# A change to a kernel

A Trainium2 kernel in raw Bass. Each change is traced through the code before it is run; then its result is given, and at the end why.

## The inputs

From the reference program:

~~~python
kernel_name = 'mk_prb_d2_jaxref_r8_3b51f5'
~~~

The reference program's inputs, by name, type and shape:

~~~text
L0_attn_x: float32 [1, 2048, 128]
L0_attn_gamma: float32 [128]
L0_attn_w_q: float32 [128, 1024]
L0_attn_w_kv: float32 [128, 2048]
L0_attn_null_kv: float32 [16, 4, 64]
L0_attn_q_scale: float32 [64]
L0_attn_k_scale: float32 [64]
L0_attn_w_out: float32 [1024, 128]
L0_ffn_ln_g: float32 [128]
L0_ffn_ln_b: float32 [128]
L0_ffn_Wr: float32 [128, 7]
L0_ffn_W1: float32 [7, 128, 512]
L0_ffn_W3: float32 [7, 128, 512]
L0_ffn_W2: float32 [7, 512, 128]
L0_ffn_W1s: float32 [128, 512]
L0_ffn_W3s: float32 [128, 512]
L0_ffn_W2s: float32 [512, 128]
L1_attn_W_q: float32 [128, 128]
L1_attn_b_q: float32 [128]
L1_attn_W_k: float32 [128, 128]
L1_attn_b_k: float32 [128]
L1_attn_W_v: float32 [128, 128]
L1_attn_b_v: float32 [128]
L1_attn_W_o: float32 [128, 128]
L1_attn_b_o: float32 [128]
L1_ffn_Wg: float32 [128, 8]
L1_ffn_W1: float32 [8, 128, 512]
L1_ffn_b1: float32 [8, 512]
L1_ffn_W2: float32 [8, 512, 128]
L1_ffn_b2: float32 [8, 128]
~~~

## The kernel

This version passes the check below. Parts that the changes do not touch are left out, as marked.

~~~python
from contextlib import ExitStack
from dataclasses import dataclass
import numpy as np
import concourse.bass as bass
from concourse import mybir
ALU = mybir.AluOpType
ACT = mybir.ActivationFunctionType
F32 = mybir.dt.float32
F16 = mybir.dt.float16
BF16 = mybir.dt.bfloat16
U32 = mybir.dt.uint32
I32 = mybir.dt.int32
# ... lines 13 to 17 left out
QW = 512
NQB = T // QW
# ... lines 20 to 36 left out
NULLS = 2
# ... lines 38 to 44 left out
PARTS = 3
# ... lines 46 to 51 left out
    def link(ins):
        count[0] += 1
        ins.then_inc(sem, 1)
        eng.wait_ge(sem, count[0])
    return link
CHUNKS = [(qt, c, QW * c, min(QW * (c + 1), P * (qt + 1))) for qt in range(NT) for c in range(qt // TPQ + 1)]
NCH = len(CHUNKS)
def spread(items, first, last, slots):
    out = [[] for _ in range(slots)]
    n = last - first + 1
    for k, it in enumerate(items):
        out[first + k * n // len(items)].append(it)
    return out
def spread_weighed(items, costs, first, last, room):
    out = [[] for _ in room]
    total, have = sum(costs), sum(room[first:last + 1])
    slot, used, limit = first, 0, room[first]
    for item, cost in zip(items, costs):
        used += cost
        while slot < last and (used - cost / 2) / total > limit / have:
            slot += 1
            limit += room[slot]
        out[slot].append(item)
    return out
class Memory:
    pass
def layer_norm(link, dve, src, dst, cen, sq, col, last, var_ready, rstd_ready, turn):
# ... lines 79 to 84 left out
    dve.tensor_scalar(col[:, 3, :], col[:, 2, :], 1.0 / D, EPS, ALU.mult, ALU.add).then_inc(var_ready, 1)
    dve.wait_ge(rstd_ready, turn)
    last(dve.tensor_tensor(dst, cen, col[:, 4, :].unsqueeze(2).to_broadcast(wide), ALU.mult))
def pick_top(link, dve, logits, best, eq, cand, first, mask, expert_less):
# ... lines 89 to 92 left out
    link(dve.tensor_tensor(cand, cand, expert_less, ALU.add))
    link(dve.tensor_reduce(first, cand, AX_X, ALU.min))
    link(dve.tensor_scalar(first, first, 100.0, None, ALU.add))
    link(dve.tensor_tensor(mask, expert_less, first.unsqueeze(2).to_broadcast(wide), ALU.is_equal))
def prepare(nc, mem, layer, dram):
    routed = E - 1 if layer == 0 else E
    capacity = CAP0 if layer == 0 else CAP1
    with ExitStack() as ctx:
        def sb(name, shape, dt=F32):
            return ctx.enter_context(nc.sbuf_tensor(f"{name}_{layer}", shape, dt))
        def sem(name):
            return ctx.enter_context(nc.semaphore(f"{name}_{layer}"))
# ... lines 105 to 120 left out
        before = sb("before", [P, 2 * NT, E])
# ... lines 122 to 124 left out
        pair = sb("pair", [P, 2, NT])
# ... lines 126 to 205 left out
        def _(dve):
# ... lines 207 to 244 left out
            for n in range(NQB):
                cols = slice(QW * n, QW * n + QW)
                dve.wait_ge(tiles_turned, TPQ * n + TPQ)
                if layer == 0:
                    dve.wait_ge(act_read, n + 1)
                    dve.tensor_scalar(mem.hT[:, cols], turned[n][:, :], vecs[:, 1:2], vecs[:, 2:3],
                                      ALU.mult, ALU.add).then_inc(hT_ready, 1)
# ... lines 252 to 261 left out
            link(dve.tensor_tensor(logits2[:, :, :], logits2[:, :, :], logits[:, :, :], ALU.add))
# ... lines 263 to 271 left out
            if layer == 0:
                link(dve.tensor_scalar(den, ediff, 1.0, None, ALU.add))
                link(dve.reciprocal(pair[:, 0, :], den))
                link(dve.tensor_tensor(pair[:, 1, :], ediff, pair[:, 0, :], ALU.mult))
            else:
                link(dve.reduce_sum(den, soft[:, :, :], AX_X))
                link(dve.reciprocal(pair[:, 0, :], den))
                link(dve.tensor_tensor(pair[:, 1, :], ediff, pair[:, 0, :], ALU.mult))
                link(dve.tensor_tensor(inv, pair[:, 0, :], pair[:, 1, :], ALU.add))
                link(dve.tensor_scalar(inv, inv, 1e-9, None, ALU.add))
                link(dve.reciprocal(inv, inv))
                link(dve.tensor_tensor(pair[:, :, :], pair[:, :, :], inv.unsqueeze(1).to_broadcast([P, 2, NT]), ALU.mult))
            dve.wait_ge(counted, 2)
            link(dve.tensor_copy(total[:, :, :], ps_tot[:, :].rearrange("p (t e) -> p t e", e=E)))
            for e in range(E):
                link(dve.tensor_tensor_scan(before[:, :, e], ones_row[:, :], total[:, :, e], 0.0, ALU.mult, ALU.add))
# ... lines 288 to 290 left out
            link(dve.tensor_tensor(pos_t, before[:, :, :], ps_cnt[:, :].rearrange("p (t e) -> p t e", e=E), ALU.add))
# ... lines 292 to 295 left out
            link(dve.tensor_scalar(keep, place, float(capacity), None, ALU.is_lt))
            chosen = small[:, 12:14, :].rearrange("p k t -> p (k t)")
            for k, first in enumerate((first1, first2)):
                link(dve.tensor_scalar(small[:, 12 + k, :], first, 100.0, float(capacity), ALU.add, ALU.mult))
            link(dve.tensor_tensor(slot, chosen, place, ALU.add))
            link(dve.tensor_tensor(slot, slot, keep, ALU.mult))
            link(dve.tensor_copy(mem.slot_from[layer][:, :], slot))
            link(dve.tensor_scalar(place, keep, -1.0, 1.0, ALU.mult, ALU.add))
            link(dve.tensor_tensor(place, place, spare[:, :], ALU.mult))
            link(dve.tensor_tensor(slot, slot, place, ALU.add))
            link(dve.tensor_copy(mem.slot_to[layer][:, :], slot))
            pair_t = pair[:, :, :].rearrange("p k t -> p (k t)")
            link(dve.tensor_tensor(mem.weights[layer][:, :], pair_t, keep, ALU.mult))
            if layer == 1:
                link(dve.tensor_tensor(pos_t, mask_t, mem.weights[layer][:, :].unsqueeze(2).to_broadcast([P, 2 * NT, E]), ALU.mult))
                link(dve.tensor_tensor(gates[:, :, :], pos[:, 0, :, :], pos[:, 1, :, :], ALU.add))
# ... lines 312 to 314 left out
                link(dve.tensor_tensor(mem.acc[:, :, :], mem.acc[:, :, :],
                                       b_o[:, :].unsqueeze(1).to_broadcast([P, NT, D]), ALU.add))
                for n in range(NQB):
                    dve.wait_ge(bias_ready, n + 1)
                    acc = mem.acc[:, TPQ * n:TPQ * n + TPQ, :].rearrange("p t d -> p (t d)")
                    link(dve.tensor_tensor(acc, acc, turned[n][:, :], ALU.add))
# ... lines 321 to 384 left out
def combine(dve, mem, layer, back, gathered, combined, part=0, parts=1):
    dve.wait_ge(gathered, 16 * CHOICES)
    for c in range(CHOICES * part // parts, CHOICES * (part + 1) // parts):
# ... lines 388 to 390 left out
        dve.scalar_tensor_tensor(out=mem.acc[:, t, :], in0=back[:, c, :], scalar=mem.weights[layer][:, c:c + 1],
                                 in1=mem.acc[:, t, :], op0=ALU.mult, op1=ALU.add).then_inc(combined, 1)
    dve.wait_ge(combined, CHOICES * (part + 1) // parts)
def experts(nc, mem, layer, dram, beside=None):
    with ExitStack() as ctx:
        def sb(name, shape, dt=F32):
            return ctx.enter_context(nc.sbuf_tensor(f"f_{name}_{layer}", shape, dt))
        def sem(name):
            return ctx.enter_context(nc.semaphore(f"f_{name}_{layer}"))
        def banks(name, n):
            return [ctx.enter_context(nc.psum_tensor(f"f_{name}{k}_{layer}", [P, QW], F32)) for k in range(n)]
# ... lines 402 to 574 left out
        def _(act):
            def unit(k, b, w, f, done, n):
                act.wait_ge(up_done, done)
# ... lines 578 to 598 left out
        def _(dve):
            def gate_unit(b, w, f, done):
                dve.wait_ge(act_done, done)
                dve.tensor_tensor(hidden[:, b, f, 0:w], act_out[:, f % 2, 0:w], ps_b[f % 2][:, 0:w],
                                  ALU.mult).then_inc(hidden_ready, 1)
            def turn_x(g, b):
                dve.wait_ge(turned, g + 1)
                if gated:
                    dve.tensor_scalar(x_t[b][:, 0:width], ps_x[b][:, 0:width], mem.vecs[:, 1:2], mem.vecs[:, 2:3],
                                      ALU.mult, ALU.add).then_inc(x_ready, 1)
                else:
                    dve.tensor_copy(x_t[b][:, 0:width], ps_x[b][:, 0:width]).then_inc(x_ready, 1)
            def take(b, done, before):
                dve.wait_ge(down_done, done)
# ... lines 613 to 617 left out
            def add_shared(q):
                dve.wait_ge(down_done, q + 1)
                acc = mem.acc[:, TPQ * q:TPQ * q + TPQ, :].rearrange("p t d -> p (t d)")
                dve.tensor_tensor(acc, ps_y[q % 2][:, :], acc, ALU.add).then_inc(y_read, 1)
# ... lines 622 to 638 left out
            if beside:
                beside.clear(dve)
            dve.memset(result[0][:, 0, 0:1], 0.0).then_inc(y_read, 2)
            dve.memset(result[0][:, 0, 1:2], 0.0).then_inc(stored[0], row_dmas)
            dve.memset(result[1][:, 0, 0:1], 0.0).then_inc(stored[1], row_dmas)
            for q in range(shared):
                for f in range(FC):
                    gate_unit(q % 2, QW, f, FC * q + f + 1)
                    if f == FC - 1 and q > 0:
                        add_shared(q - 1)
            if gated:
                add_shared(NQB - 1)
            turn_x(0, 0)
            run(dve, step)
SLOTS0 = [(qb, kb) for qb in range(NQB) for kb in range(TPQ * qb + TPQ)]
NS0 = len(SLOTS0)
KT0 = NT + 1
ENDS0 = [SLOTS0.index((qb, TPQ * qb + TPQ - 1)) for qb in range(NQB)]
LATE0 = [c for c in range(NCH) if CHUNKS[c][0] >= NT - TPQ]
EARLY0 = [[c for c in range(NCH) if CHUNKS[c][0] // TPQ == qb] for qb in range(NQB - 1)]
QK_UNITS0 = NT // 2
V_UNITS0 = (KT0 + TPQ - 1) // TPQ
WINDOW = 32
WPC = QW // WINDOW
NW = NULLS + T // WINDOW
TAB_W = KT0 + NQB * NW
NPROB = 4
RING0 = 3
PAIR_LOADS0 = 4
# ... lines 668 to 687 stand in the diff
SPREAD_AT0 = {(end + 5) % NS0: qb for qb, end in enumerate(ENDS0)}
SCALE_AT0 = {(end + 6) % NS0: qb for qb, end in enumerate(ENDS0)}
OUT_AT0 = {(end + 7) % NS0: qb for qb, end in enumerate(ENDS0)}
TAIL0 = 8
@dataclass
class Unit:
    kind: str
    what: tuple
    at: int
    num: int
    acts: bool
    nth: int
    free: tuple
class Ring0:
    def __init__(self, last=None):
        self.at, self.counts = 0, [0, 0]
        self.last = list(last or [None] * RING0)
    def put(self, kind, what, acts=False):
        bank = self.at % RING0
        unit = Unit(kind, what, self.at, sum(self.counts), acts, self.counts[acts], self.last[bank])
        self.last[bank] = (acts, unit.nth)
        self.at += 1
        self.counts[acts] += 1
        return unit
    def skip(self):
        self.at += 1
    def carried(self):
        assert self.at % RING0 == 0
        return [(acts, nth - self.counts[acts]) for acts, nth in self.last]
# ... lines 717 to 723 left out
def mask_queries(pe, mem, blocks):
    for h in range(2):
        lo, last = P // 2 * h, []
        for a in range(2):
            select, mask = mask_half(mem, a, h, lo, P)
            last.append(pe.matmul(blocks[a][:, lo:P], select, mask, start=False, stop=h == 1))
# ... lines 730 to 738 left out
def prologue0():
    ring = Ring0()
    out = [ring.put("qk", (0, u), True) for u in range(QK_UNITS0)]
    out += [ring.put("v", (0, u), True) for u in range(V_UNITS0)]
    out += [ring.put("trans", (0, k, g)) for g in range(NQB) for k in range(2)]
    out += [ring.put("nulls", (0, a)) for a in range(2)]
    for qb in range(NQB - 1):
        for n, c in enumerate(EARLY0[qb]):
            out += [ring.put("max", (0, a, c)) for a in range(2)]
            if n == 2 and qb > 0:
                out.append(ring.put("turn", (0, qb - 1)))
    while ring.at % RING0:
        ring.skip()
    return out, ring
def is_born(x, qb, first):
    return not (first and x == 0) if qb == NQB - 1 else x < 2
def slots0(first, last):
    ring = Ring0(CARRIED0[0] if first else CARRIED0[1])
    out = []
    total = 2 * NS0 + (TAIL0 if last else 0)
    def ahead_of_sums(n):
        x, s = divmod(n, NS0)
        tail = x == 2
        more = not tail and not (last and x == 1)
        one = []
        if not tail:
            if more and s == NULLS_AT0:
                one += [ring.put("nulls", (x + 1, a)) for a in range(2)]
            for which, c in MAX_AT0[s]:
                if which == "late" or more:
                    one += [ring.put("max", ((x + (which == "early")), a, c)) for a in range(2)]
        if s in TURN_AT0 and not tail:
            ahead, qb = TURN_AT0[s]
            if more or not ahead:
                one.append(ring.put("turn", (x + ahead, qb)))
        if s in DEN_AT0 and not is_born(x, DEN_AT0[s], first):
            ring.skip()
        elif s in DEN_AT0:
            one.append(ring.put("den", (x, DEN_AT0[s]), True))
        return one
    def behind_sums(n):
        x, s = divmod(n, NS0)
# ... lines 781 to 798 stand in the diff
        out.append((n + 1, *divmod(n + 1, NS0), ones[1], twos))
    while ring.at % RING0:
        ring.skip()
    return out, ring
CARRIED0 = [prologue0()[1].carried(), None]
CARRIED0[1] = slots0(True, False)[1].carried()
assert slots0(False, False)[1].carried() == CARRIED0[1]
BASE0 = prologue0()[1], slots0(True, False)[1], slots0(False, False)[1]
def base0(i):
    pro, one, mid = [(sum(b.counts), *b.counts) for b in BASE0]
    if isinstance(i, int) and i == 0:
        return pro
    return tuple(i * m + (p + f - m) for p, f, m in zip(pro, one, mid))
def place0(kind, what, first, last):
    for _, _, _, one, two in slots0(first, last)[0]:
        for unit in one + two:
            if unit.kind == kind and unit.what == what:
                return unit
def first_col0(qb, kb):
    return max(P * (kb - TPQ * qb) - NULLS, 0)
def attention0(nc, mem, dram):
    with ExitStack() as ctx:
        def sb(name, shape, dt=F32):
            return ctx.enter_context(nc.sbuf_tensor(f"a0_{name}", shape, dt))
        def sem(name):
            return ctx.enter_context(nc.semaphore(f"a0_{name}"))
        w_qkv, w_loaded = mem.w_qkv, mem.w_loaded
        w_out = [sb(f"w_out{x}", [P, D]) for x in range(2)]
        raw = sb("raw", [P, NT, 2 * P])
        sq = sb("sq", [P, 2, TPQ, 2 * P])
        ssq = sb("ssq", [P, NT * 4])
        rnorm = sb("rnorm", [P, NT * 4])
        newton = sb("newton", [P, 2, NT * 4])
# ... lines 832 to 856 left out
        ring = [ctx.enter_context(nc.psum_tensor(f"a0_ring{k}", [P, QW], F32)) for k in range(RING0)]
# ... lines 858 to 881 left out
        ss_done = sem("ss_done")
# ... lines 883 to 887 left out
        def bank_of(unit):
            return ring[unit.at % RING0]
# ... lines 890 to 894 left out
        def _(sp):
            def load_pair(x, pair):
                for a in range(2):
                    sp.dma_start(table[x][:, a, :], flat(dram["head_table"][bass.ds(2 * pair + a, 1), :, :])).then_inc(pair_loaded[x], 16)
                for dst, src in ((k_hi, mem.null_hi), (k_lo, mem.null_lo)):
                    sp.dma_start(dst[x][:, 0:NULLS].unsqueeze(1), src[:, bass.ds(pair, 1), :]).then_inc(pair_loaded[x], 16)
            def load_out(x, pair):
                sp.dma_start(w_out[x][:, :], flat(dram["w_out"][bass.ds(pair, 1), :, :])).then_inc(wo_loaded[x], 16)
            def load_nulls(x, pair):
                sp.dma_start(values[x][0:NULLS, 0, :, :].rearrange("n a d -> n (a d)"),
                             flat(dram["null_v"][bass.ds(pair, 1), :, :])).then_inc(null_loaded[x], 16)
# ... lines 906 to 921 left out
            def step(i, first=False, last=False):
                full, base_v, base_a = base0(i)
                for n, x, s, one, two in slots0(first, last)[0]:
                    more = x == 0 or (x == 1 and not last)
                    if s == 0 and more:
                        if not (first and x == 0):
                            sp.wait_ge(exp_done, i * (2 * NS0) + NS0 * x)
# ... lines 929 to 933 left out
                    for unit in one + two:
                        if unit.kind == "turn":
                            sp.wait_ge(done_v, base_v + unit.nth + 1)
                            turn_row(unit.what[0] % 2, unit.what[1])
                        if unit.kind == "den":
                            sp.wait_ge(done_a, base_a + unit.nth + 1)
                            turn_den()
                        if unit.kind == "v" and unit.what[1] == 0:
                            sp.wait_ge(done_a, base_a + unit.nth + 1)
                            load_nulls(unit.what[0] % 2, 2 * i + x + 1)
                        if unit.kind == "v" and unit.what[1] == V_UNITS0 - 1 and not last:
                            sp.wait_ge(ring_full, full + unit.num + 1)
                            sp.dma_start(w_qkv[:, :], flat(dram["w_qkv"][bass.ds(2 * i + x + 2, 1), :, :])).then_inc(w_loaded, 16)
                    if s == TAIL0 and more:
                        if not (first and x == 0):
                            sp.wait_ge(ring_full, full + place0("out", (x, NQB - 1), first, last).num + 1)
# ... lines 950 to 958 left out
            for unit in prologue0()[0]:
                if unit.kind == "turn":
                    sp.wait_ge(done_v, unit.nth + 1)
                    turn_row(*unit.what)
                if unit.kind == "v" and unit.what[1] == 0:
                    sp.wait_ge(done_a, unit.nth + 1)
                    load_nulls(0, 0)
                if unit.kind == "v" and unit.what[1] == V_UNITS0 - 1:
# ... lines 967 to 973 left out
        def _(pe):
            def free(unit, base):
                if unit.free is not None:
                    acts, nth = unit.free
                    pe.wait_ge(done_a if acts else done_v, base[1 + acts] + nth + 1)
            def put(unit, base, pair, i):
                kind, what, bank = unit.kind, unit.what, bank_of(unit)
                free(unit, base)
                if kind == "nulls":
                    x, a = what
                    if a == 0:
                        loads = 1 if i is None else i + 1 + x // 2
                        pe.wait_ge(pair_loaded[x % 2], loads * (16 * PAIR_LOADS0))
                        pe.wait_ge(hi_done, pair * (2 * NQB) + 2 * NQB)
# ... lines 988 to 991 left out
                elif kind == "max":
# ... lines 993 to 1000 left out
                    if diag:
                        other = ring[(unit.at - 1) % RING0]
                        first_mm, mm = mask_queries(pe, mem, (other[:, hi - lo - P:hi - lo], bank[:, hi - lo - P:hi - lo]))
                        first_mm.then_inc(ring_full, 1)
                elif kind == "qk":
                    u = what[1]
                    if u == 0:
                        pe.wait_ge(w_loaded, 16 * pair + 16)
# ... lines 1009 to 1018 left out
                elif kind == "trans":
                    _, k, g = what
                    pe.wait_ge(qn_done, pair * NQB + g + 1)
                    for j in range(TPQ):
                        mm = pe.transpose(bank[:, P * j:P * j + P], raw[:, TPQ * g + j, P * k:P * k + P], mem.ident[:, :])
                elif kind == "turn":
                    pe.wait_ge(neg_ready, pair * NQB + what[1] + 1)
                    mm = pe.transpose(bank[:, :].bitcast(F16)[0:2 * TPQ, 0:P], neg_max[:, :], mem.ident_h[:, :])
                elif kind == "den":
                    x, qb = what
                    end = ENDS0[qb]
                    pe.wait_ge(added, i * (2 * NS0) + NS0 * x + end + 1 - (NS0 if qb == NQB - 1 else 0))
                    pe.wait_ge(exp_done, i * (2 * NS0) + NS0 * x + end + 1 - (NS0 if qb == NQB - 1 else 0))
# ... lines 1032 to 1050 left out
            def scores(x, s):
# ... lines 1052 to 1065 left out
                def masked(at, skip, wide):
                    blocks = [st[:, a, at:at + wide] for a in range(2)]
                    return mask_keys(pe, mem, blocks, P + skip, P + skip + wide)
                mm = products(kb, c0, slice(QW * qb + c0, QW * qb + QW), r >= 0)
                if r >= 0:
                    skip = NULLS if r == 0 else 0
                    mm = masked(c0, skip, P - skip)
# ... lines 1073 to 1088 left out
            def step(i, first=False, last=False):
                base = base0(i)
                begun = i * (2 * NS0)
                for n, x, s, one, two in slots0(first, last)[0]:
                    for unit in one:
                        put(unit, base, 2 * i + unit.what[0], i)
                    if n % 2 == 0 and x < 2:
                        if s == 0:
                            pe.wait_ge(null_loaded[x], 16 * i + 16)
                        for m in (n, n + 1):
                            if SLOTS0[m % NS0][1] == 0:
                                pe.wait_ge(row_loaded[SLOTS0[m % NS0][0]], 64 * i + 32 * x + 32)
                            if m >= 2 or not first:
                                pe.wait_ge(exp_done, begun + m - 1)
                            scores(x, m % NS0)
                    if n % 2 == 1:
                        for m in (n - 3, n - 2):
                            if (m < 0 and first) or m >= 2 * NS0:
                                continue
                            px, ps = divmod(m, NS0)
# ... lines 1109 to 1112 left out
                    for unit in two:
                        put(unit, base, 2 * i + unit.what[0], i)
            pe.wait_ge(zeroed, ZEROED0)
            pe.wait_ge(halves_loaded, 16 * HALF_LOADS0)
            for unit in prologue0()[0]:
                put(unit, (0, 0, 0), 0, None)
# ... lines 1119 to 1123 left out
        def _(act):
# ... lines 1125 to 1129 left out
            def take(unit, base, count=0):
                kind, what, bank = unit.kind, unit.what, bank_of(unit)
                act.wait_ge(ring_full, base[0] + unit.num + 1)
                if kind == "qk":
                    u = what[1]
                    act.activation(raw[:, 2 * u:2 * u + 2, :].rearrange("p t c -> p (t c)"), bank[:, :], ACT.Copy).then_inc(done_a, 1)
                elif kind == "v":
                    x, u = what[0] % 2, what[1]
                    tiles = slice(TPQ * u, min(TPQ * u + TPQ, KT0))
                    rows = slice(0, P if u < V_UNITS0 - 1 else NULLS)
# ... lines 1140 to 1146 left out
                elif kind == "trans":
# ... lines 1148 to 1151 left out
            def squares(pair, g, taken):
                act.wait_ge(done_a, taken)
                if not (isinstance(pair, int) and pair == 0 and g < 2):
                    act.wait_ge(ss_done, pair * NQB + g - 1)
                act.activation(sq[:, g % 2, :, :], raw[:, TPQ * g:TPQ * g + TPQ, :], ACT.Square).then_inc(sq_done, 1)
            def step(i, first=False, last=False):
                base = base0(i)
                for n, x, s, one, two in slots0(first, last)[0]:
                    slots = i * (2 * NS0) + n
                    more = x == 0 or (x == 1 and not last)
                    if s in TAKE_AT0 and is_born(x, TAKE_AT0[s], first):
                        take_out(TAKE_AT0[s], slots - 2, i * (2 * NQB) + outs_before(x, TAKE_AT0[s]))
                    if x < 2:
                        qb, kb = SLOTS0[s]
                        c0, r = first_col0(qb, kb), kb - TPQ * qb
                        act.wait_ge(st_full, slots + 1)
                        if n >= NPROB or not first:
                            act.wait_ge(pv_done, slots - NPROB + 1)
                            act.wait_ge(added, slots - NPROB + 1)
                        for a in range(2):
                            at = r + TPQ * (NQB - 1)
                            e = act.activation(prob[:, s % NPROB, a, c0:QW], ps_st[s % 2][:, a, c0:QW], ACT.Exp,
                                               bias=table[x][:, a, at:at + 1])
                            if r == TPQ - 1:
                                e = act.activation(prob[:, s % NPROB, a, 0:NULLS], ps_st[s % 2][:, a, 0:NULLS], ACT.Exp,
                                                   bias=table[x][:, a, at + 1:at + 2])
                        e.then_inc(exp_done, 1)
                    for unit in one + two:
                        if unit.kind == "den":
# ... lines 1181 to 1190 stand in the diff
                    take(unit, (0, 0, 0))
                    if unit.kind == "qk" and unit.what[1] % 2 == 1:
                        squares(0, unit.what[1] // 2, unit.nth + 1)
            step(0, first=True)
            with act.Fori(1, PAIRS // 2 - 1) as i:
                step(i)
            step(PAIRS // 2 - 1, last=True)
        @block.gpsimd
        def _(pool):
            def add(i, n, x, s, first, last):
                qb, kb = SLOTS0[s]
                r, c0 = kb - TPQ * qb, first_col0(qb, kb)
                slots = i * (2 * NS0) + n
                into = prob_sum[:, qb % 2, :, :]
                here = prob[:, s % NPROB, :, :]
                if kb == 0 or r == TPQ - 1:
                    return
                pool.wait_ge(exp_done, slots + 1)
                if kb == 1:
                    if qb >= 2 or x == 1 or not first:
                        pool.wait_ge(pv_done, slots - s + ENDS0[(qb + 2) % NQB] + 1 - (NS0 if qb < 2 else 0))
                    before = prob[:, (s - 1) % NPROB, :, :]
                    if c0 > 0:
                        pool.tensor_tensor(into[:, :, 0:c0], before[:, :, 0:c0],
                                           ones[:, 0:1].unsqueeze(1).to_broadcast([P, 2, c0]), ALU.mult)
                    pool.tensor_tensor(into[:, :, c0:QW], before[:, :, c0:QW], here[:, :, c0:QW],
                                       ALU.add).then_inc(added, 2)
                else:
                    pool.wait_ge(added, slots)
                    pool.tensor_tensor(into[:, :, c0:QW], into[:, :, c0:QW], here[:, :, c0:QW],
                                       ALU.add).then_inc(added, 2 if r == TPQ - 2 else 1)
            def step(i, first=False, last=False):
                for n in range(2 * NS0):
                    add(i, n, n // NS0, n % NS0, first, last)
# ... lines 1225 to 1241 left out
            for k in range(2):
                pool.wait_ge(combined, k + 2)
                pool.tensor_tensor(mem.acc[:, :, :], mem.acc[:, :, :], back[k][:, :, :], ALU.add).then_inc(combined, 1)
# ... lines 1245 to 1249 left out
        def _(dve):
            def take(unit, base, pair, i):
# ... lines 1252 to 1259 left out
                    qt, n, lo, hi = CHUNKS[c]
                    at, count = NULLS + WPC * n, (hi - lo) // WINDOW
                    dve.reduce_max(maxima[:, qt // TPQ, a, qt % TPQ, at:at + count],
                                   bank[:, 0:hi - lo].rearrange("p (w k) -> p w k", k=WINDOW), AX_X).then_inc(done_v, 1)
                elif kind == "trans":
                    x, k, g = what
                    (hi, lo), at = (((q_hi, q_lo), 0), ((k_hi, k_lo), NULLS))[k]
                    cols = slice(at + QW * g, at + QW * g + QW)
                    dve.wait_ge(hi_done, pair * (2 * NQB) + 2 * g + k + 1)
                    dve.scalar_tensor_tensor(out=lo[x % 2][:, cols], in0=bank[:, :], scalar=mem.scales[:, k:k + 1],
                                             in1=hi[x % 2][:, cols], op0=ALU.mult, op1=ALU.subtract).then_inc(done_v, 1)
                elif kind == "turn":
                    qb = what[1]
                    if not (isinstance(pair, int) and pair == 0 and qb < 2):
                        dve.wait_ge(row_loaded[(qb + 2) % NQB], 32 * pair + (32 if qb >= 2 else 0))
                    dve.tensor_copy(max_row[qb % 2][:, :], bank[:, :].bitcast(F16)[0:2 * TPQ, 0:P]).then_inc(done_v, 1)
                elif kind == "out":
                    qb = what[1]
                    acc = mem.acc[:, TPQ * qb:TPQ * qb + TPQ, :].rearrange("p t d -> p (t d)")
                    dve.tensor_tensor(acc, bank[:, :], acc, ALU.add).then_inc(done_v, 1)
            def negate(x, qb, pair, done):
                dve.wait_ge(done_v, done)
                count = NULLS + WPC * (qb + 1)
                at = KT0 + NW * qb
                lift = table[x][:, :, at:at + count].unsqueeze(2).to_broadcast([P, 2, TPQ, count])
                dve.tensor_tensor(level[:, :, :, 0:count], maxima[:, qb, :, :, 0:count], lift, ALU.add).then_inc(neg_step, 1)
                dve.wait_ge(neg_step, pair * NQB + qb + 1)
                dve.reduce_max(neg_max[:, :], level[:, :, :, 0:count].rearrange("p a j n -> p (a j) n"), AX_X,
                               negate=True).then_inc(neg_ready, 1)
            def sums(pair, g):
# ... lines 1290 to 1309 stand in the diff
                                                  op0=ALU.add, op1=ALU.mult))
            def normalise(pair, g):
                rows = raw[:, TPQ * g:TPQ * g + TPQ, :].rearrange("p t (g d) -> p t g d", d=DH0)
                r = rnorm[:, 4 * TPQ * g:4 * TPQ * (g + 1)].rearrange("p (t g) -> p t g", g=4)
                dve.tensor_tensor(rows, rows, r.unsqueeze(3).to_broadcast([P, TPQ, 4, DH0]), ALU.mult).then_inc(qn_done, 1)
            def invert(count):
                dve.wait_ge(den_turned, 32 * count + 32)
                dve.reciprocal(rden_rows[:, :], den_rows[:, :]).then_inc(inverted, 1)
            def scale_out(qb, count):
                dve.wait_ge(rden_loaded, 32 * count + 32)
                dve.wait_ge(ot_read, count + 1)
                dve.tensor_tensor(out_t[:, :], out_raw[qb % 2][:, :], rden[:, :], ALU.mult).then_inc(scaled, 1)
            def step(i, first=False, last=False):
                base = base0(i)
                for n, x, s, one, two in slots0(first, last)[0]:
                    slots = i * (2 * NS0) + n
                    more = x == 0 or (x == 1 and not last)
                    if s in INVERT_AT0 and is_born(x, INVERT_AT0[s], first):
                        invert(i * (2 * NQB) + outs_before(x, INVERT_AT0[s]))
                    if s in SCALE_AT0 and is_born(x, SCALE_AT0[s], first):
                        scale_out(SCALE_AT0[s], i * (2 * NQB) + outs_before(x, SCALE_AT0[s]))
                    for unit in one:
                        if not unit.acts:
                            take(unit, base, 2 * i + unit.what[0], i)
                    if s in NEG_AT0 and x < 2:
                        ahead, qb = NEG_AT0[s]
                        if more or not ahead:
                            top = max(u.nth for u in one if u.kind == "max")
                            negate((x + ahead) % 2, qb, 2 * i + x + ahead, base[1] + top + 1)
                    for unit in two:
                        if not unit.acts:
# ... lines 1341 to 1358 stand in the diff
            for unit in prologue0()[0]:
                if not unit.acts:
                    take(unit, (0, 0, 0), 0, 0)
                    if unit.kind == "max" and unit.what[1] == 1:
                        for qb in range(NQB - 1):
                            if unit.what[2] == EARLY0[qb][-1]:
                                negate(0, qb, 0, unit.nth + 1)
            step(0, first=True)
            with dve.Fori(1, PAIRS // 2 - 1) as i:
                step(i)
            step(PAIRS // 2 - 1, last=True)
SLOTS1 = [(qb, m) for qb in range(NQB) for m in range(TPQ * (qb + 1) // 2)]
NS1 = len(SLOTS1)
LAST_QB = NQB - 1
LATE1 = [c for c in range(NCH) if CHUNKS[c][0] >= NT - TPQ]
EARLY1 = [c for c in range(NCH) if CHUNKS[c][0] < NT - TPQ]
LATE_SLOTS1 = len(LATE1) // 2
NEG_AT1 = {LATE_SLOTS1 - 1: (0, LAST_QB), 9: (1, 0), 13: (1, 1), NS1 - 1: (1, 2)}
TURN_AT1 = {0: (0, 2), LATE_SLOTS1: (0, LAST_QB), 10: (1, 0), 14: (1, 1)}
TURNS_BEFORE1 = LAST_QB
OUT_AT1 = {1: (0, LAST_QB), 3: (1, 0), 7: (2, 1), 13: (3, 2)}
TRANS_AT1 = {NS1 + 5: 0, NS1 + 9: 1, NS1 + 15: 2, 2 * NS1 + 1: LAST_QB}
PROJ_AT1 = {NS1 + 7: 0, NS1 + 11: 1, NS1 + 17: 2, 2 * NS1 + 1: LAST_QB}
RING1 = 3
PRODUCTS1 = 32
ROWS1 = PRODUCTS1 + 1 + 2 * DH1
FOLD1 = DH1 + 1
HEAD_LOADS1 = 9
GROUP_LOADS = 2 * HEAD_LOADS1 + 1
SCALE1 = float(1 / np.sqrt(np.float32(DH1)))
def units1(first, last):
    at = TURNS_BEFORE1 if first else 0
    for n in range(2 * NS1 + (2 if last else 0)):
        x, s = divmod(n, NS1)
        more = x == 0 or (x == 1 and not last)
# ... lines 1394 to 1397 left out
        else:
            pairs = [(1 - x, c) for c in EARLY1[2 * (s - LATE_SLOTS1):2 * (s - LATE_SLOTS1) + 2]] if more else []
        one, two = [], []
        for where, pair in zip((one, two), pairs):
            where.append(("max", pair, at if where is one else None))
        if pairs:
            at += 2
        if s in TURN_AT1 and x < 2:
            ahead, qb = TURN_AT1[s]
            if not (first and n == 0) and (more or not ahead):
                one.append(("turn", (x + ahead, qb), at))
                at += 1
        if pairs:
            two[0] = ("max", pairs[1], at)
            at += 2
        if s in OUT_AT1 and not (first and n < NS1 and s == 1):
            t, qb = OUT_AT1[s]
            two.append(("out", (x, t, qb), at))
            at += 2 if n == 1 else 1
        if last and n in TRANS_AT1:
            two.append(("trans", TRANS_AT1[n], at))
            at += 1
        if last and n in PROJ_AT1:
            two.append(("proj", PROJ_AT1[n], at))
            at += 1
        yield n, x, s, one, two, at
RING_STEP1 = [u[-1] for u in units1(False, False)][-1]
assert RING_STEP1 == [u[-1] for u in units1(True, False)][-1] and RING_STEP1 % RING1 == 0
def project1(nc, mem, dram, parts, values_all):
    with ExitStack() as ctx:
        def sb(name, shape, dt=F32):
            return ctx.enter_context(nc.sbuf_tensor(f"p1_{name}", shape, dt))
        def sem(name):
            return ctx.enter_context(nc.semaphore(f"p1_{name}"))
# ... lines 1432 to 1438 left out
        part = sb("part", [P, 2, PARTS, NT, P], BF16)
# ... lines 1440 to 1459 left out
        def _(pe):
# ... lines 1461 to 1465 left out
            for n in range(2 * PARTS):
                pe.wait_ge(parts_ready, n + 1)
                for half in range(2):
                    u = 2 * n + half
                    if u >= 4:
                        pe.wait_ge(turned_read, u - 3)
                    for j in range(NT // 2):
                        mm = pe.transpose(ps_t[u % 4][:, P * j:P * j + P],
                                          part[:, n // PARTS, n % PARTS, NT // 2 * half + j, :], mem.ident_b[:, :])
                    mm.then_inc(turned_full, 1)
        @block.scalar
        def _(act):
# ... lines 1478 to 1481 left out
            for n in range(2 * PARTS):
                for half in range(2):
                    u = 2 * n + half
# ... lines 1485 to 1487 left out
                    act.copy(part_t[:, n % 2, 2 * QW * half:2 * QW * (half + 1)], ps_t[u % 4][:, :]).then_inc(turned_read, 1)
# ... lines 1489 to 1492 left out
        def _(dve):
            link = chain(dve, step)
            for t in range(NT):
                dve.wait_ge(projected, t + 1)
                dve.tensor_tensor(raw[:, t, :], ps[t % 2][:, 0:3 * P], bias[:, :], ALU.add).then_inc(raw_ready, 1)
            dve.wait_ge(raw_ready, NT)
            cos, sin = rope[:, 0, :, :], rope[:, 1, :, :]
            for k in range(2):
# ... lines 1501 to 1509 left out
                link(dve.tensor_tensor(view[:, :, :, 1, :], by_head(a_sin), by_head(b_cos), ALU.add))
                for n in range(PARTS):
                    ins = dve.tensor_copy(part[:, k, n, :, :], turned[:, :, :])
                    ins.then_inc(parts_ready, 1)
                    dve.wait_ge(parts_ready, PARTS * k + n + 1)
                    if n < PARTS - 1:
                        link(dve.tensor_tensor(turned[:, :, :], turned[:, :, :], part[:, k, n, :, :], ALU.subtract))
def attention1(nc, mem, dram, out):
    with ExitStack() as outer:
        parts = nc.dram_tensor("parts1", (2, PARTS, P, T), BF16).ap()
# ... lines 1520 to 1524 left out
def first_memory1(ctx, nc):
# ... lines 1526 to 1533 left out
    own.ps_mx = [ctx.enter_context(nc.psum_tensor(f"a1_mx{k}", [P, QW], F32)) for k in range(2)]
# ... lines 1535 to 1540 left out
def set_ones1(eng, own, x):
    ones_twice = float(np.array([0x3F803F80], np.uint32).view(np.float32)[0])
# ... lines 1543 to 1545 left out
def load_operands1(sp, own, parts, x, g):
    for a in range(2):
        def part(k, n):
            return parts[k, n].rearrange("(g f) t -> g f t", f=DH1)[bass.ds(2 * g + a, 1), :, :]
        at = 64 * a
        for n in range(2):
            sp.dma_start(own.qs[x][at + 16 * n:at + 16 * n + 16, :],
                         part(0, n).to_broadcast([2, DH1, T])).then_inc(own.loaded[x], 16)
# ... lines 1554 to 1558 left out
        for n, (pq, pk) in enumerate(((0, 2), (2, 0))):
            rows = slice(at + 1 + DH1 * n, at + 1 + DH1 * (n + 1))
            sp.dma_start(own.qs[x][rows, :], flat(part(0, pq))).then_inc(own.loaded[x], 16)
            sp.dma_start(own.ks[x][rows, :], flat(part(1, pk))).then_inc(own.loaded[x], 16)
# ... lines 1563 to 1565 left out
def max_pair1(pe, mem, own, x, c, banks, full, done, free):
    qt, _, lo, hi = CHUNKS[c]
    diag = hi == P * (qt + 1)
    for a in range(2):
        rows = slice(64 * a, 64 * a + ROWS1)
        if free[a] is not None:
            pe.wait_ge(done, free[a])
# ... lines 1573 to 1579 left out
def max_reduce1(dve, own, a, c, bank, full, wanted, done):
    qt, n, lo, hi = CHUNKS[c]
    dve.wait_ge(full, wanted)
    dve.reduce_max(own.maxima[:, qt // TPQ, a, qt % TPQ, n:n + 1], bank[:, 0:hi - lo], AX_X).then_inc(done, 1)
class FirstMaxima:
    def __init__(self, own, dram, parts, values_all):
        self.own, self.dram, self.parts, self.values_all = own, dram, parts, values_all
# ... lines 1587 to 1612 left out
def attend1(nc, mem, dram, out, parts, values_all, own):
    with ExitStack() as ctx:
        def sb(name, shape, dt=F32):
            return ctx.enter_context(nc.sbuf_tensor(f"a1_{name}", shape, dt))
        def sem(name):
            return ctx.enter_context(nc.semaphore(f"a1_{name}"))
        qs, ks, values, maxima = own.qs, own.ks, own.values, own.maxima
        prob = sb("prob", [P, 2, 2, 2, QW])
        sums = sb("sums", [P, 2, QW])
# ... lines 1622 to 1630 left out
        ring = own.ps_mx + [ctx.enter_context(nc.psum_tensor("a1_mx2", [P, QW], F32))]
# ... lines 1632 to 1646 left out
        def bank_of(at):
            return ring[at % RING1]
# ... lines 1649 to 1654 left out
        def _(sp):
            def turn_row(x, qb, turns, done):
                sp.wait_ge(ring_done, done)
# ... lines 1658 to 1661 left out
            def step(i, first=False, last=False):
                base = RING_STEP1 * i
                for n, x, s, one, two, _ in units1(first, last):
                    for kind, what, at in one + two:
# ... lines 1666 to 1685 left out
        def _(pool):
# ... lines 1687 to 1689 left out
            for k in range(2):
                pool.wait_ge(combined, k + 1)
                pool.tensor_tensor(mem.acc[:, :, :], mem.acc[:, :, :], back[:, NT * k:NT * k + NT, :],
                                   ALU.add).then_inc(combined, 1)
        @block.tensor
        def _(pe):
# ... lines 1696 to 1726 left out
            def outputs(i, t, qb, at, base, size):
                pe.wait_ge(ring_done, base + at - 2)
                pe.wait_ge(ot_read, 2 * NQB * i + t)
                for j in range(TPQ):
                    mm = pe.matmul(bank_of(at)[:, 2 * FOLD1 * j:2 * FOLD1 * (j + 1)], sums[:, qb % 2, P * j:P * j + P],
                                   own.fold[:, :], start=True, stop=True)
                mm.then_inc(ring_full, size)
            def units(i, base, x, some, n):
                nonlocal turned_at
                for kind, what, at in some:
# ... lines 1737 to 1746 left out
                    elif kind == "trans":
# ... lines 1748 to 1759 left out
            def step(i, first=False, last=False):
                base = RING_STEP1 * i
                for n, x, s, one, two, _ in units1(first, last):
                    for k, some in enumerate((one, two)):
# ... lines 1764 to 1785 left out
        def _(act):
            def take_out(i, n, qb):
                act.wait_ge(pv_done, i * (2 * NS1) + n)
                act.activation(sums[:, qb % 2, :], ps_ot[:, :], ACT.Copy).then_inc(ot_read, 1)
# ... lines 1790 to 1809 left out
        def _(dve):
# ... lines 1811 to 1820 left out
            def units(i, base, x, some, n):
                for kind, what, at in some:
# ... lines 1823 to 1835 left out
                    elif kind == "trans":
                        dve.wait_ge(ring_full, base + at + 1)
                        dve.tensor_copy(normed_t[:, :], bank_of(at)[:, :]).then_inc(ring_done, 1)
                    elif kind == "proj":
# ... lines 1840 to 1843 left out
                        dve.tensor_tensor(acc, acc, bank_of(at)[:, :], ALU.add).then_inc(ring_done, 1)
            def normalise(qb, taken):
                dve.wait_ge(ring_done, taken)
                tiles = slice(TPQ * qb, TPQ * qb + TPQ)
                view = heads[:, tiles, :].rearrange("p t (h f) -> p t h f", f=FOLD1)
                dve.reciprocal(rden[:, :, :], view[:, :, :, DH1]).then_inc(fin_step, 1)
                dve.wait_ge(fin_step, qb + 1)
                dve.tensor_tensor(normed[:, :, :].rearrange("p t (h f) -> p t h f", f=DH1), view[:, :, :, 0:DH1],
                                  rden[:, :, :].unsqueeze(3).to_broadcast([P, TPQ, H1, DH1]), ALU.mult).then_inc(norm_ready, 1)
            def step(i, first=False, last=False):
                base = RING_STEP1 * i
                for n, x, s, one, two, after in units1(first, last):
                    units(i, base, x, one, n)
                    for unit in two:
# ... lines 1858 to 1861 left out
                        if last and kind == "out" and n > NS1 + 1:
                            normalise(what[2], base + at + 1)
# ... lines 1864 to 1870 left out
def build(nc, dram, out, phases="0af1AFs"):
    mem = Memory()
    with ExitStack() as ctx:
        def sb(name, shape, dt=F32):
            return ctx.enter_context(nc.sbuf_tensor(name, shape, dt))
# ... lines 1876 to 1987 left out
def kernel(**inputs):
# ... lines 1989 to 1993 left out
    for name, a in every.items():
        a = np.ascontiguousarray(a)
        arrays[f"in_{name}"] = a
        dram[name] = nc.dram_tensor(f"in_{name}", a.shape, mybir.dt.from_np(a.dtype), kind="ExternalInput").ap()
# ... lines 1998 to 2001 left out
~~~

## The check

Each version is built for the chip and then run in the instruction-level simulator with its race detector on. The run must end, and the outputs must be finite and agree with the reference within bounds. A version can fail by a data race, a semaphore race, a deadlock, NaN or inf, wrong values, a read of memory that it has not written, or a refusal by the build. The simulator fills memory that was never written with NaN and refuses most reads of bytes that still belong to an earlier tile.

## Change 1, to the kernel above

~~~diff
--- before.py
+++ after.py
@@ -668,20 +668,34 @@
 ZEROED0 = 12
 NEWTON = 3
 NEWTON_STEPS = 3 + 3 * NEWTON
-EARLY_AT0 = {0: (17, 20), 1: (21, 28), 2: (29, NS0 - 1)}
+EARLY_AT0 = {0: (19, 22), 1: (23, 30), 2: (30, NS0 - 1)}
 MAX_AT0 = [[("late", c) for c in part] for part in spread(LATE0, 0, len(LATE0) - 1, NS0)]
 for qb0, (begin, end) in EARLY_AT0.items():
     for slot0, part0 in enumerate(spread(EARLY0[qb0], begin, end, NS0)):
         MAX_AT0[slot0] += [("early", c) for c in part0]
-NULLS_AT0 = len(LATE0)
-V_AT0 = {QK_UNITS0 + u: u for u in range(V_UNITS0)}
-SQUARE_AT0 = {2 * g + 2: g for g in range(NQB)}
-SUM_AT0 = {2 * g + 3: g for g in range(NQB)}
-NEWTON_AT0 = 9
-NORM_AT0 = {10 + g: g for g in range(NQB)}
-TRANS_AT0 = {12 + g: g for g in range(NQB)}
+NULLS_AT0 = len(LATE0) + 3
+class Ahead0:
+    def __init__(self, qk):
+        self.qk = {qk + u: u for u in range(QK_UNITS0)}
+        self.square = {qk + 2 * g + 2: g for g in range(NQB)}
+        self.sum = {qk + 2 * g + 3: g for g in range(NQB)}
+        self.newton = {qk + 2 * NQB + 2 + k: k for k in range(NEWTON + 1)}
+        self.norm = {qk + 2 * NQB + NEWTON + 3 + g: g for g in range(NQB)}
+FIRST0 = Ahead0(0)
+AFTER_FIRST0 = Ahead0(19)
+NEXT0 = Ahead0(11)
+FIRST_V_AT0 = {QK_UNITS0 + u: u for u in range(V_UNITS0)}
+FIRST_TRANS_AT0 = {15 + g: g for g in range(NQB)}
+V_AT0 = {4 + u: u for u in range(V_UNITS0)}
+TRANS_AT0 = {2 * g + 1: g for g in range(NQB)}
+def raws0(first, last, x):
+    if x >= 2 or last:
+        return []
+    if first and x == 0:
+        return [(1, FIRST0), (2, AFTER_FIRST0)]
+    return [(x + 2, NEXT0)]
 NEG_AT0 = {len(LATE0) - 1: (0, NQB - 1)} | {end: (1, qb) for qb, (_, end) in EARLY_AT0.items()}
-TURN_AT0 = {1: (0, 2), 17: (0, NQB - 1), 22: (1, 0), 30: (1, 1)}
+TURN_AT0 = {1: (0, 2), 17: (0, NQB - 1), 24: (1, 0), 32: (1, 1)}
 DEN_AT0 = {(end + 2) % NS0: qb for qb, end in enumerate(ENDS0)}
 TAKE_AT0 = {(end + 3) % NS0: qb for qb, end in enumerate(ENDS0)}
 INVERT_AT0 = {(end + 4) % NS0: qb for qb, end in enumerate(ENDS0)}
@@ -781,18 +795,22 @@
         tail = x == 2
         more = not tail and not (last and x == 1)
         two = []
-        if more and s < QK_UNITS0:
-            two.append(ring.put("qk", (x + 1, s), True))
-        if more and s in V_AT0:
-            two.append(ring.put("v", (x + 1, V_AT0[s]), True))
-        if more and s in TRANS_AT0:
-            two += [ring.put("trans", (x + 1, k, TRANS_AT0[s])) for k in range(2)]
+        for pair, at in raws0(first, last, x):
+            if s in at.qk:
+                two.append(ring.put("qk", (pair, at.qk[s]), True))
+        v_at, trans_at = (FIRST_V_AT0, FIRST_TRANS_AT0) if first and x == 0 else (V_AT0, TRANS_AT0)
+        if more and s in v_at:
+            two.append(ring.put("v", (x + 1, v_at[s]), True))
+        if more and s in trans_at:
+            two += [ring.put("trans", (x + 1, k, trans_at[s])) for k in range(2)]
         if s in OUT_AT0 and not is_born(x, OUT_AT0[s], first):
             ring.skip()
         elif s in OUT_AT0:
             two.append(ring.put("out", (x, OUT_AT0[s])))
         return two
     for n in range(0, total, 2):
+        while n == NS0 and ring.at % RING0:
+            ring.skip()
         ones = [ahead_of_sums(n), ahead_of_sums(n + 1)]
         twos = behind_sums(n) + behind_sums(n + 1)
         out.append((n, *divmod(n, NS0), ones[0], []))
@@ -1181,10 +1199,11 @@
                             take(unit, base, i * (2 * NQB) + outs_before(*unit.what))
                         elif unit.acts or unit.kind == "trans":
                             take(unit, base)
-                    if more and s in SQUARE_AT0:
-                        g = SQUARE_AT0[s]
-                        taken = place0("qk", (x + 1, 2 * g + 1), first, last).nth + 1
-                        squares(2 * i + x + 1, g, base[2] + taken)
+                    for pair, at in raws0(first, last, x):
+                        if s in at.square:
+                            g = at.square[s]
+                            taken = place0("qk", (pair, 2 * g + 1), first, last).nth + 1
+                            squares(2 * i + pair, g, base[2] + taken)
             act.wait_ge(zeroed, ZEROED0)
             for unit in prologue0()[0]:
                 if unit.acts or unit.kind == "trans":
@@ -1290,20 +1309,21 @@
                 dve.wait_ge(sq_done, pair * NQB + g + 1)
                 view = sq[:, g % 2, :, :].rearrange("p t (g d) -> p (t g) d", d=DH0)
                 dve.reduce_sum(ssq[:, 4 * TPQ * g:4 * TPQ * (g + 1)], view, AX_X).then_inc(ss_done, 1)
-            def inverse_roots(pair):
-                done = 0
+            def inverse_roots(pair, part):
+                done = 3 * part
                 def link(ins):
                     nonlocal done
                     done += 1
                     ins.then_inc(newton_step, 1)
                     dve.wait_ge(newton_step, pair * NEWTON_STEPS + done)
-                dve.wait_ge(ss_done, pair * NQB + NQB)
                 half, square = newton[:, 0, :], newton[:, 1, :]
-                link(dve.tensor_scalar(ssq[:, :], ssq[:, :], 1e-24, None, ALU.max))
-                link(dve.tensor_scalar(square.bitcast(I32), ssq[:, :].bitcast(I32), 1, None, ALU.logical_shift_right))
-                dve.tensor_scalar(half, ssq[:, :], -0.5, None, ALU.mult)
-                link(dve.tensor_scalar(rnorm[:, :].bitcast(I32), square.bitcast(I32), -1.0, float(0x5F3759DF), ALU.mult, ALU.add))
-                for _ in range(NEWTON):
+                if part == 0:
+                    dve.wait_ge(ss_done, pair * NQB + NQB)
+                    link(dve.tensor_scalar(ssq[:, :], ssq[:, :], 1e-24, None, ALU.max))
+                    link(dve.tensor_scalar(square.bitcast(I32), ssq[:, :].bitcast(I32), 1, None, ALU.logical_shift_right))
+                    dve.tensor_scalar(half, ssq[:, :], -0.5, None, ALU.mult)
+                    link(dve.tensor_scalar(rnorm[:, :].bitcast(I32), square.bitcast(I32), -1.0, float(0x5F3759DF), ALU.mult, ALU.add))
+                else:
                     link(dve.tensor_tensor(square, rnorm[:, :], rnorm[:, :], ALU.mult))
                     link(dve.tensor_tensor(square, square, half, ALU.mult))
                     link(dve.scalar_tensor_tensor(out=rnorm[:, :], in0=square, scalar=1.5, in1=rnorm[:, :],
@@ -1341,18 +1361,20 @@
                             if unit.kind == "out" and first and unit.what == (0, 0):
                                 dve.wait_ge(combined, 4)
                             take(unit, base, 2 * i + unit.what[0], i)
-                    if more and s in SUM_AT0:
-                        sums(2 * i + x + 1, SUM_AT0[s])
-                    if more and s == NEWTON_AT0:
-                        inverse_roots(2 * i + x + 1)
-                    if more and s in NORM_AT0:
-                        normalise(2 * i + x + 1, NORM_AT0[s])
+                    for pair, at in raws0(first, last, x):
+                        if s in at.sum:
+                            sums(2 * i + pair, at.sum[s])
+                        if s in at.newton:
+                            inverse_roots(2 * i + pair, at.newton[s])
+                        if s in at.norm:
+                            normalise(2 * i + pair, at.norm[s])
             dve.memset(maxima[:, :, :, :, :], -BIG).then_inc(cleared, 1)
             dve.wait_ge(cleared, 1)
             dve.wait_ge(zeroed, ZEROED0)
             for g in range(NQB):
                 sums(0, g)
-            inverse_roots(0)
+            for part in range(NEWTON + 1):
+                inverse_roots(0, part)
             for g in range(NQB):
                 normalise(0, g)
             dve.wait_ge(pair_loaded[0], 16 * PAIR_LOADS0)
~~~

### Trace

1. Hunks in diff order.
 - Constants: `EARLY_AT0`, `NULLS_AT0`, `TURN_AT0` move. `Ahead0` gives slots for qk, square, sum, newton and norm. The first half-step gets its own V and TRANS tables, and `raws0` picks which pairs are projected. Touches `raw`, `sq`, `ssq`, `rnorm`, ring banks, `hi_done`, `w_loaded`.
 - `behind_sums`: qk now comes from `raws0`. `while n == NS0` realigns the ring.
 - ScalarE: `squares` per `raws0`.
 - VectorE: `inverse_roots(pair, part)` is split into four parts over `newton_step`.
 - VectorE step and prologue: sums, newton and norm follow the new tables.

2. Sizes. `EARLY_AT0` has keys 0 to 2 and is indexed over `range(NQB - 1)`, so NQB = 4. QW = 512 and P = 128 give TPQ = 4 and NT = 16. `SLOTS0` has 4+8+12+16 = 40 entries, so NS0 = 40 and ENDS0 = [3, 11, 23, 39]. QK_UNITS0 = 8, KT0 = 17, V_UNITS0 = 5. LATE0 holds tiles 12 to 15 with 4 chunks each, 16 in all. Therefore `NULLS_AT0 = len(LATE0) + 3` = 19, against 16 before.

3. Do the build asserts still hold? `assert slots0(False, False)[1].carried() == CARRIED0[1]` compares the end states of the first and middle steps. Both are realigned to a multiple of 3 at n = 40. From there x = 1 issues the same units in both: `raws0` gives `[(3, NEXT0)]`, the plain V and TRANS tables apply, and `is_born` differs only for x = 0. The last owners of each bank, relative to the counts, agree. The assert holds.

4. Weights. In the first step x = 0, qk for pair 1 is at slots 0-7 and v for pair 1 at 8-12. SP reloads `w_qkv` with pair 2i+x+2 = 2 after v unit 4, and qk for pair 2 is at 19-26 behind `w_loaded` >= 48. In x = 1, v for pair 2 is at 4-8, the reload brings pair 3, and qk for pair 3 is at 11-18. A middle step repeats this. The last step projects nothing, since the preceding step has already projected both of its pairs. The order v(p), load(p+1), qk(p+1) is kept by `sp.wait_ge(ring_full, full + unit.num + 1)` and the `w_loaded` wait.

5. Is `raw` overwritten too early? Pair 1 is normalised at 14-17 and its transposes are listed at 15-18. Pair 2's qk result enters `raw` from slot 19, after ScalarE waits on a `ring_full` count that lies beyond the transposes. By the Trainium skill's PSUM page, matmuls start and complete in program order, so that count covers their reads.

6. Newton. Part 0 links three instructions, done 0 to 3. Parts 1, 2 and 3 start at 3, 6 and 9 and link three each, ending at 12 = NEWTON_STEPS. FIRST0 uses slots 10-13, AFTER_FIRST0 29-32 and NEXT0 21-24, each after the last sum (9, 28, 20) and before the first norm (14, 33, 25). The counts agree.

7. Now the order within a slot pair. The loop builds `ones = [ahead_of_sums(n), ahead_of_sums(n + 1)]`, then `twos = behind_sums(n) + behind_sums(n + 1)`. It appends entry n with `ones[0], []` and entry n+1 with `ones[1], twos`. A behind unit of an even slot n is thus issued after the ahead units of slot n+1. Does any ahead unit at an odd slot need a behind unit of the even slot before it?

8. First step, x = 0, n = 18. `FIRST_TRANS_AT0 = {15 + g}` puts g = 0, 1, 2, 3 at slots 15, 16, 17, 18. Slot 15 is issued in entry 15, slots 16 and 17 in entry 17, and slot 18 in the twos of entry 19. `NULLS_AT0` = 19 is in `ones[1]` of that same entry 19.

9. PE walks entry 19: `for unit in one: put(...)` comes first, `for unit in two: put(...)` last. The nulls unit has what = (1, 0), so pair = 1, and with a == 0 it executes `pe.wait_ge(hi_done, pair * (2 * NQB) + 2 * NQB)`, a wait for 16.

10. Who can have raised `hi_done` by then? VectorE's trans waits `hi_done` at `pair * (2 * NQB) + 2 * g + k + 1`, one count per trans unit in order. The ScalarE lines that do the increment are left out, but this numbering fixes one per trans. The prologue's eight give 8. Pair 1's g = 0, 1, 2 give six more, 14. Counts 15 and 16 belong to g = 3, whose transposes PE issues only after the nulls wait in its own stream. ScalarE's take of g = 3 waits `ring_full` for those transposes. PE therefore waits on work that stands behind its own wait.

11. Could this be a miscount of parity? The old tables put the last trans at 15 and nulls at 16: behind(15) is in the twos of entry 15, ahead(16) in entry 16, so trans came first. The new pair 18 and 19 falls inside one even-odd pair, which reverses it. The early max of slot 19 is in the same `one` list, behind nulls, and does not help.

12. Do other steps suffer? In x = 1 and the middle steps `TRANS_AT0` is 1, 3, 5, 7, far ahead of 19. Only the first half-step is affected, and every run meets it.

13. Remaining places. Slot 30 holds qb1's last chunk and qb2's first two. `negate` takes the largest nth in `one`, which VectorE has already issued, so its wait is satisfiable. TURN at 24 and 32 follows NEG at 22 and 30. `values` for pair x+1 is written from slot 4, while the previous pair's last products are issued at n = 41, that is s = 1, earlier on PE. No earlier fault appears.

14. Weighing: the PE self-wait on `hi_done` >= 16 in entry 19 of the first step is certain on every schedule, since the count can reach only 14. ScalarE, VectorE, GpSimd and SP then run dry behind PE. No race or wrong value is found ahead of it. The forecast is a deadlock.

Verdict before the run: it deadlocks (chance of passing: 3 in 100).

### Result

The version deadlocked.

~~~text
DeadlockException: Deadlock detected!
simulate(): machine quiescent with 47 timeline(s) still parked — deadlock:
  core 0 I-10896: parked on SemWait { wait: SyncWait { sync_type: semaphore, id: 150, ant_name: Some("a0_exp_done"), wait_mode: sem_ge_imm, wait_value: Some(21), wait_reg: None }, receive_overhead_ns: 8 }
  core 0 I-11910: parked on SemWait { wait: SyncWait { sync_type: semaphore, id: 146, ant_name: Some("a0_ring_full"), wait_mode: sem_ge_imm, wait_value: Some(130), wait_reg: None }, receive_overhead_ns: 7 }
  core 0 I-1274: parked on SemWait { wait: SyncWait { sync_type: semaphore, id: 147, ant_name: Some("a0_done_v"), wait_mode: sem_ge_imm, wait_value: Some(119), wait_reg: None }, receive_overhead_ns: 0 }
  core 0 I-2501: parked on SemWait { wait: SyncWait { sync_type: semaphore, id: 166, ant_name: Some("a0_hi_done"), wait_mode: sem_ge_imm, wait_value: Some(16), wait_reg: None }, receive_overhead_ns: 29 }
[cut]
~~~

## Trying a fix

Steps 8 to 10 found it: `a0_hi_done` at `wait_value: Some(16)` is PE's nulls wait in entry 19, ahead of g = 3's transposes. Moving `NULLS_AT0` to 20 puts nulls behind them. `EARLY_AT0` must then also start at 20, since its maxima likely rest on that wait.

~~~diff
--- before.py
+++ after.py
@@ -669,10 +669,10 @@
 NEWTON = 3
 NEWTON_STEPS = 3 + 3 * NEWTON
-EARLY_AT0 = {0: (19, 22), 1: (23, 30), 2: (30, NS0 - 1)}
+EARLY_AT0 = {0: (20, 22), 1: (23, 30), 2: (30, NS0 - 1)}
 MAX_AT0 = [[("late", c) for c in part] for part in spread(LATE0, 0, len(LATE0) - 1, NS0)]
 for qb0, (begin, end) in EARLY_AT0.items():
     for slot0, part0 in enumerate(spread(EARLY0[qb0], begin, end, NS0)):
         MAX_AT0[slot0] += [("early", c) for c in part0]
-NULLS_AT0 = len(LATE0) + 3
+NULLS_AT0 = len(LATE0) + 4
 class Ahead0:
     def __init__(self, qk):
~~~

Slot 18's transposes leave in `twos` of entry 19 and nulls in `ones` of entry 20, the order the old slots 15 and 16 had. The four early chunks fall on 20, 20, 21, 22, so `NEG_AT0` keeps key 22 with maxima present. Ring positions move, but both steps still realign at 40. The remaining risk is a second fault in left-out lines that the deadlock hid. Chance of passing: 86 in 100.

The patched version passed the check.

The run confirms that the new order clears the deadlock with no second fault behind it; the patched version was not run on a chip. The patch cures the fault. The `EARLY_AT0` hunk rests on a guess at left-out lines, and no run tested it alone. It gives up one slot for qb 0's early maxima: two chunks now share slot 20. The later half-steps also issue nulls one slot later, which their transposes at slots 1 to 7 did not call for. No other place needs mending.

## Why change 1 failed

The deciding rule comes from the code: PE runs its stream in order, and `slots0` issues an even slot's `behind_sums` units after the next slot's `ahead_of_sums` units. Before the change the last transposes were at 15 and nulls at 16, in different entries.

The first nulls unit has number 73 + 56 = 129, so its taker needs `a0_ring_full` 130: I-11910 is likely VectorE.

A chip would hang too: the cycle lies in the program's own waits, and the Trainium skill's TensorE page lets only weight loads move ahead, matmuls staying in program order.

The trace in hindsight. The forecast was right. Steps 7 to 10 decided it. The message confirms the wait for 16; the value 14 is not printed.
Step 4 is false in "The last step projects nothing": `if more and s in v_at` still holds at x = 0 of the last step, so five v units for pair 2i+1 are put at slots 4 to 8. Of the ring units only qk is absent there, and with it the squares, sums, Newton parts and normalising.
Step 10 leaned on ScalarE lines left out, inferring one `hi_done` count per transpose unit from VectorE's wait; the result agrees.
The weight, `raw`, `newton_step` and `values` orders of steps 4, 5, 6 and 13 also stand in the patched version.

To carry over. When a change moves units between slots of a static schedule that merges two slots, write out the merged issue order of each engine and check that no semaphore count an engine waits for depends on work that the same engine issues behind that wait, above all where the first pass has its own table.
